# A change to a kernel

A Trainium2 kernel in raw Bass. Each change is traced through the code before it is run; then its result is given, and at the end why.

## The inputs

The reference program's inputs, by name, type and shape:

~~~text
x: float32 [8, 512, 256]
ctx_1024: float32 [8, 1024, 256]
L0_xattn_cos: float32 [1024, 32]
L0_xattn_sin: float32 [1024, 32]
L0_xattn_ln_lat_g: float32 [256]
L0_xattn_ln_lat_b: float32 [256]
L0_xattn_ln_ctx_g: float32 [256]
L0_xattn_ln_ctx_b: float32 [256]
L0_xattn_Wq: float32 [256, 1024]
L0_xattn_Wkv: float32 [256, 2048]
L0_xattn_Wo: float32 [1024, 256]
L0_xattn_bo: float32 [256]
L0_ffn_shared_up: float32 [1, 256, 1024]
L0_ffn_shared_down: float32 [1, 1024, 256]
L0_ffn_routed_up: float32 [8, 256, 1024]
L0_ffn_routed_down: float32 [8, 1024, 256]
L0_ffn_router_w: float32 [256, 8]
~~~

## The kernel

This version passes the check below. Parts that the changes do not touch are left out, as marked.

~~~python
from contextlib import ExitStack
import concourse.bass as bass
from concourse import mybir
F32 = mybir.dt.float32
F32R = mybir.dt.float32r
I32 = mybir.dt.int32
ALU = mybir.AluOpType
ACT = mybir.ActivationFunctionType
AX = mybir.AxisListType
P = 128
ZERO = 368
EPS = 1e-5
# ... lines 13 to 17 left out
        self.B, self.N, self.D = x.shape
        self.S = ctx.shape[1]
        self.HD = 2 * cos.shape[1]
        self.INNER = Wq.shape[1]
        self.PAIRS = self.INNER // P
        self.KD = self.D // P
# ... lines 24 to 29 left out
def prepare(nc, sh, x, ctx_in, cos, sin, lat_g, lat_b, ctx_g, ctx_b, Wq, Wkv, Wo, wpack, ctxT, latT, keep):
    KD, KT, QT, PAIRS, D, B = sh.KD, sh.KT, sh.QT, sh.PAIRS, sh.D, sh.B
    with ExitStack() as es:
        def sb(name, shape, dt=F32):
            return es.enter_context(nc.sbuf_tensor(name, shape, dt))
        def ps(name, shape, dt=F32):
            return es.enter_context(nc.psum_tensor(name, shape, dt))
        def sem(name):
            return es.enter_context(nc.semaphore(name))
        ident, cosT, sinT, wo, ones = keep["ident"], keep["cosT"], keep["sinT"], keep["wo"], keep["ones"]
# ... lines 40 to 55 left out
        s_tabin, s_wo, s_w = sem("s_tabin"), sem("s_wo"), [sem(f"s_w_{i}") for i in range(3)]
# ... lines 57 to 64 left out
        s_cin, s_xin = [sem(f"s_cin{i}") for i in range(2)], [sem(f"s_xin{i}") for i in range(2)]
# ... lines 66 to 78 left out
        def _(sp):
# ... lines 80 to 120 left out
        def _(pool):
            for i in range(2):
                pool.sem_inc(s_clo[i], 1)
# ... lines 124 to 130 left out
            pool.memset(keep["zero"][:], 0.0).then_inc(s_const, 1)
# ... lines 132 to 147 left out
        def _(v):
            v.sem_inc(s_xlo, 1)
# ... lines 150 to 162 left out
            def stats(src, st, mv, ve, tiles, s_stat, s_var, at):
# ... lines 164 to 172 left out
                v.tensor_tensor(ve[:], mv[:, :, 1], ve[:], ALU.add).then_inc(s_var, 1)
# ... lines 174 to 182 left out
            def two(h):
# ... lines 184 to 186 left out
                def shift_ctx(i):
                    v.wait_ge(s_crstd, 2 * h + i + 1)
                    v.scalar_tensor_tensor(T[i]["shift"][:], T[i]["mv"][:, :, 0], -1.0, T[i]["r"][:], ALU.mult, ALU.mult).then_inc(s_cshift, 1)
                def stats_x(i):
                    v.wait_ge(s_xin[i], 16 * h + 16)
# ... lines 192 to 218 left out
        def _(pe):
# ... lines 220 to 243 left out
        def _(act):
            act.wait_ge(s_tabT, 1)
            for n, dst in enumerate((cosT, sinT)):
                for k in range(2):
                    last = act.activation(dst[:, 512 * k:512 * k + 512], tp[2 * n + k][:].rearrange("p a b -> p (a b)"), ACT.Copy)
            last.then_inc(s_tab, 1)
            act.sem_inc(s_cfull, 1)
            act.sem_inc(s_xfull, 1)
            for t in range(3):
                act.wait_ge(s_w[t], 16)
                for k in range(KD):
                    act.activation(w_split[:, :, t, 0, k], w4[:, t, k], ACT.Copy).then_inc(s_hi, 1)
            act.wait_ge(s_tabin, 16 * 6)
            def scale_shift(full, split, k, cols, src, n):
                how = dict(bias=gb[:, n + 1, k:k + 1], scale=gb[:, n, k:k + 1])
                act.activation(full[:, k, cols], src[:].rearrange("p a b -> p (a b)"), ACT.Identity, **how)
                return act.activation(split[:, 0, k, cols], src[:].rearrange("p a b -> p (a b)"), ACT.Identity, **how)
            with act.Fori(0, B // 2) as h:
# ... lines 262 to 275 left out
                for i in range(2):
                    act.wait_ge(s_xlo, 2 * h + 1)
                    act.wait_ge(s_xout[i], 16 * h + 16)
# ... lines 279 to 285 stand in the diff
            return es.enter_context(nc.sbuf_tensor(name, shape, dt))
        def ps(name, shape, dt=F32):
            return es.enter_context(nc.psum_tensor(name, shape, dt))
        def sem(name):
            return es.enter_context(nc.semaphore(name))
        ident, cosT, sinT, wo, ones, logits = (keep[n] for n in ("ident", "cosT", "sinT", "wo", "ones", "logits"))
        STEPS = KT
# ... lines 293 to 310 stand in the diff
        ctxs = [sb(f"ctxs{i}", [P, 2, KD, HS], F32R) for i in range(2)]
        lats = sb("lats", [P, 2, KD, N], F32R)
        kT = sb("kT", [P, S])
        kT_swap = sb("kT_swap", [P, S])
        k_rope = sb("k_rope", [P, S])
        k_split = [sb(f"k_split{i}", [P, 2, S], F32R) for i in range(2)]
        v_nat = [sb(f"v_nat{i}", [P, KT, 2 * P]) for i in range(2)]
# ... lines 318 to 325 stand in the diff
        x_out = sb("x_out", [P, QT, D])
        xn = sb("xn", [P, QT, D])
        xn_T = sb("xn_T", [P, KD, N])
        xn_split = sb("xn_split", [P, 2, KD, N], F32R)
# ... lines 330 to 333 left out
        scores = [ps(f"scores{i}", [P, 2, N]) for i in range(2)]
        pv_ps = ps("pv_ps", [P, N])
        den_ps = ps("den_ps", [P, N])
        proj = [ps(f"proj{i}", [P, N]) for i in range(2)]
        s_w = [sem(f"s_w1{i}") for i in range(2)]
        s_wv = sem("s_wv")
        s_ctx, s_lat = [sem(f"s_ctx{i}") for i in range(2)], sem("s_lat")
        s_xin = sem("s_xin")
# ... lines 342 to 347 stand in the diff
        s_khi, s_klo = sem("s_khi"), sem("s_klo")
        s_qhi, s_qlo = sem("s_qhi"), sem("s_qlo")
        s_scores = sem("s_scores")
        s_exp = sem("s_exp")
        s_clip = sem("s_clip")
        s_pv = sem("s_pv")
# ... lines 354 to 363 stand in the diff
        s_start = sem("s_start")
        s_xnlo = sem("s_xnlo")
        s_lg, s_lgout = sem("s_lg"), sem("s_lgout")
        s_rw = sem("s_rw")
        s_out = sem("s_out")
# ... lines 369 to 379 stand in the diff
                sp.dma_start(w[i][:].rearrange("p a b k n -> p (a b k n)").bitcast(F32),
                             wpack[p, :, 0:4 * KD * P]).then_inc(s_w[i], 16)
            def load_ctx(b, half):
                src = ctxT[b].rearrange("p (a k n) -> p a k n", a=2, k=KD)[:, :, :, HS * half:HS * half + HS]
                sp.dma_start(ctxs[half][:].bitcast(F32), src).then_inc(s_ctx[half], 16)
            def load_lat(b):
                sp.dma_start(lats[:].rearrange("p a k n -> p (a k n)").bitcast(F32), latT[b]).then_inc(s_lat, 16)
# ... lines 387 to 389 left out
            load_w(0, 0)
            load_ctx(0, 0)
            load_ctx(0, 1)
            load_lat(0)
            load_w(1, 1)
            for p in range(PAIRS):
                half = slice(P * (p % 2), P * (p % 2) + P)
                sp.dma_start(wv[:, p // 2, :, :, half].bitcast(F32),
                             wpack[p, :, 4 * KD * P:].rearrange("p (a k n) -> p a k n", a=2, k=KD)).then_inc(s_wv, 16)
            with nc.allow_non_contiguous_dma(reason="one row to all partitions"):
                sp.dma_start(bo_bc[:], bo.rearrange("(a n) -> a n", a=1).broadcast_to((P, D))).then_inc(s_bo, 16)
# ... lines 401 to 406 stand in the diff
                sp.wait_ge(s_proj, 3 * i + 3)
                load_w(2 + i, i)
            def store_norm(to, n):
                sp.wait_ge(s_xn, n)
                sp.dma_start(xn_d[to].rearrange("(p t) d -> p t d", p=P), xn[:]).then_inc(s_xnout, 16)
                sp.wait_ge(s_start, n)
                sp.dma_start(start[to].rearrange("(p t) d -> p t d", p=P), x_out[:]).then_inc(s_out, 16)
# ... lines 414 to 437 stand in the diff
            sp.wait_ge(s_out, 16 * (B + 1))
            sp.wait_ge(s_xnout, 16 * (B + 2))
            sp.wait_ge(s_xnTout, 16 * (B + 2))
            sp.wait_ge(s_lat, 16 * (B + 1))
            for i in range(2):
                sp.wait_ge(s_ctx[i], 16 * (B + 1))
                sp.wait_ge(s_w[i], 16 * (2 + B * PAIRS // 2))
        @block.gpsimd
        def _(pool):
            flat = xs.rearrange("r n d -> (r n d)").rearrange("(c p z) -> c p z", p=P, z=ZERO)
# ... lines 448 to 460 stand in the diff
            for i in range(2):
# ... lines 462 to 478 stand in the diff
            pe.sem_inc(s_pv, PROBS)
# ... lines 480 to 486 left out
            def project(i, to, which, rows):
                products(proj[to][:], lambda a, k: w[i][:, which, a, k],
                         lambda m, k: rows[:, m, k]).then_inc(s_proj, 1)
            def project_v(duo, vbank, to):
                for t in range(2):
                    tile = slice((2 * (vbank % 2) + t) * P, (2 * (vbank % 2) + t + 1) * P)
                    last = products(proj[to][:, 256 * t:256 * t + 256], lambda a, k: ctxs[vbank // 2][:, a, k, tile],
                                    lambda m, k: wv[:, duo, m, k])
                last.then_inc(s_proj, 1)
            def score(i, j):
                for n, (a, m) in enumerate(((0, 0), (0, 1), (1, 0))):
                    for head in range(2):
                        own = slice(64 * head, 64 * head + 64)
# ... lines 500 to 505 stand in the diff
            for i in range(2):
                pe.wait_ge(s_w[i], 16)
                for n in range(3):
                    if 3 * i + n >= 2:
                        pe.wait_ge(s_projout, 3 * i + n - 1)
                    project(i, (3 * i + n) % 2, n // 2, ctxs[n] if n < 2 else lats)
            pe.wait_ge(s_wv, 16 * PAIRS)
            for n in range(VBANKS):
                pe.wait_ge(s_projout, n + 5)
                project_v(0, n, n % 2)
            pe.wait_ge(s_klo, 1)
            pe.wait_ge(s_qlo, 1)
# ... lines 518 to 540 stand in the diff
                    if j < STEPS - 2:
                        score(p % 2, j + 2)
                    else:
# ... lines 544 to 607 stand in the diff
                act.activation(kT[:, 512 * half:512 * half + 512], proj[src][:], ACT.Copy).then_inc(s_projout, 1)
            def copy_q(i, src):
                act.activation(q_split[i][:, 0], proj[src][:], ACT.Copy).then_inc(s_qhi, 1)
                act.activation(qT[:], proj[src][:], ACT.Copy).then_inc(s_projout, 1)
# ... lines 612 to 622 stand in the diff
                        copy_k(n, (3 * i + n) % 2)
                    else:
                        copy_q(i, (3 * i + n) % 2)
            for n in range(VBANKS):
                act.wait_ge(s_proj, n + 7)
                copy_v(0, n, n % 2)
            for j in range(2):
                act.wait_ge(s_scores, j + 1)
                exponentiate(j)
            def copy_norm(k, src):
                act.activation(xn_split[:, 0, k], proj[src][:], ACT.Copy)
                act.activation(xn_T[:, k], proj[src][:], ACT.Copy).then_inc(s_projout, 1)
            def copy_logits(to, n):
                act.wait_ge(s_lg, n)
# ... lines 637 to 654 stand in the diff
                                act.wait_ge(s_rope, b * PAIRS + (p + 2))
# ... lines 656 to 662 stand in the diff
                                act.wait_ge(s_xnTout, b * 16 + 16)
# ... lines 664 to 692 stand in the diff
            def times_cos():
# ... lines 694 to 701 stand in the diff
                v.tensor_tensor(q_split[i][:, 1], qT[:], q_split[i][:, 0].bitcast(F32), ALU.subtract).then_inc(s_qlo, 1)
            for i in range(2):
                v.wait_ge(s_projout, 3 * i + 2)
# ... lines 705 to 719 stand in the diff
            v.wait_ge(s_bo, 16)
            def norm_stats(m):
                for t in range(QT):
                    last = v.bn_stats(n_stats[:, t], x_out[:, t])
# ... lines 724 to 730 left out
                v.tensor_tensor(n_var[:], n_mv[:, :, 1], n_var[:], ALU.add).then_inc(s_nvar, 1)
            def norm(m):
                v.wait_ge(s_nrstd, m)
                v.wait_ge(s_xnout, 16 * m)
                for t in range(QT):
                    last = v.tensor_scalar(xn[:, t], x_out[:, t], n_mv[:, t, 0:1], n_rstd[:, t:t + 1], ALU.subtract, ALU.mult)
                last.then_inc(s_xn, 1)
# ... lines 738 to 804 stand in the diff
def experts(nc, sh, start, xn_d, xnT, xs, ys, shared_up, shared_down, routed_up, routed_down, out, ffn):
    KD, QT, D, B, N, E, F = sh.KD, sh.QT, sh.D, sh.B, sh.N, sh.E, sh.F
    FT = F // P
    NT = B * QT
    TILES = sh.TILES
    LATE = 2
    HEAD = B - LATE
    with ExitStack() as es:
        def sb(name, shape, dt=F32):
            return es.enter_context(nc.sbuf_tensor(name, shape, dt))
        def sem(name):
            return es.enter_context(nc.semaphore(name))
# ... lines 817 to 820 left out
        xT = [sb(f"xT{i}", [P, 2, KD, N], F32R) for i in range(2)]
        rows = [sb(f"rows{i}", [P, QT, D]) for i in range(2)]
        hid = [sb(f"hid{i}", [P, N]) for i in range(2)]
        hid_split = [sb(f"hid_split{i}", [P, 2, N], F32R) for i in range(4)]
# ... lines 825 to 827 left out
        before = sb("before", [P, E, E])
        steps_n = sb("steps_n", [P, E, E])
        tile_no = sb("tile_no", [P, TILES, E - 1])
        probs = sb("r_probs", [P, NT, E])
# ... lines 832 to 837 left out
        n_tiles, ends, base, count = sb("r_nt", [P, E]), sb("r_ends", [P, E]), sb("r_base", [P, E]), sb("r_cnt", [P, E])
# ... lines 839 to 878 left out
        s_out = sem("f_out")
# ... lines 880 to 882 left out
        def _(sp):
# ... lines 884 to 893 left out
            def load_rows(r, i):
                src = xn_d[HEAD + r - TILES] if isinstance(r, int) and r >= TILES else xs[r]
                sp.dma_start(rows[i][:], src.rearrange("(p t) d -> p t d", p=P)).then_inc(s_rows[i], 16)
            def load_shared(b, i):
                sp.dma_start(xT[i][:].rearrange("p a k n -> p (a k n)").bitcast(F32), xnT[b]).then_inc(s_shT[i], 16)
            sp.sem_inc(s_yout, 16)
# ... lines 900 to 936 left out
            with sp.Fori(0, B // 2) as h:
                for i in range(2):
                    b = h * 2 + i
                    sp.wait_ge(s_comb, b + 1)
                    sp.dma_start(out[b].rearrange("(p t) d -> p t d", p=P), acc[:, bass.ds(b * QT, QT)]).then_inc(s_out, 16)
            sp.wait_ge(s_out, 16 * B)
        @block.gpsimd
        def _(pool):
# ... lines 945 to 1008 left out
        def _(pe):
# ... lines 1010 to 1072 left out
        def _(act):
# ... lines 1074 to 1091 left out
            def body(T, u, r, nxt, n, k):
# ... lines 1093 to 1102 left out
                if batch_of(T, r) is None:
                    act.wait_ge(s_dn, FT * T + FT)
                    act.wait_ge(s_yout, 16 * r + 16)
                    act.activation(y_sb[:], yp[:], ACT.Copy).then_inc(s_y, 1)
            tiles(act, body)
        @block.vector
        def _(v):
            step = [0]
            def then(ins):
                step[0] += 1
                ins.then_inc(s_r, 1)
                v.wait_ge(s_r, step[0])
# ... lines 1115 to 1178 left out
            def split_rows(r, u, T, i):
                bank = tp[i % 2][:].rearrange("p a b -> p (a b)")
# ... lines 1181 to 1183 left out
                if i < 2:
                    v.tensor_copy(xT[u][:, 0, i], bank).then_inc(s_xhi, 1)
# ... lines 1186 to 1202 left out
            def body(T, u, r, nxt, n, k):
# ... lines 1204 to 1206 left out
                for f in () if by_gpsimd else range(2, FT + (0 if nxt is None else 2)):
# ... lines 1208 to 1212 left out
                    if isinstance(r, int) and (r, f) in COMBINE:
                        combine(COMBINE.index((r, f)))
                b = batch_of(T, r)
                if b is not None:
                    v.wait_ge(s_dn, FT * T + FT)
                    part = acc[:, bass.ds(b * QT, QT)]
                    v.tensor_tensor(part, yp[:], part, ALU.add).then_inc(s_y, 1)
# ... lines 1220 to 1226 left out
def build(nc, x, ctx_1024, cos, sin, lat_g, lat_b, ctx_g, ctx_b, Wq, Wkv, Wo, bo,
          shared_up, shared_down, routed_up, routed_down, router_w, out):
    sh = Shapes(x, ctx_1024, cos, Wq, routed_up)
    KD, PAIRS, B, N, D = sh.KD, sh.PAIRS, sh.B, sh.N, sh.D
    def dram(name, shape):
        return nc.dram_tensor(name, shape, F32, kind="Internal").ap()
    wpack = dram("wpack", (PAIRS, P, 3 * 2 * KD * P))
    ctxT = dram("ctx_parts", (B, P, 2 * KD * sh.S))
    latT = dram("lat_parts", (B, P, 2 * KD * N))
    start = dram("result_start", (B, N, D))
    xn_d = dram("normed", (B, N, D))
# ... lines 1238 to 1243 stand in the diff
        ident = sb("ident", [P, P])
        logits = sb("logits", [P, B * sh.QT, sh.E])
        with ExitStack() as es1:
            def sb1(name, shape, dt=F32):
                return es1.enter_context(nc.sbuf_tensor(name, shape, dt))
# ... lines 1249 to 1255 stand in the diff
        "L0_xattn_ln_ctx_g", "L0_xattn_ln_ctx_b", "L0_xattn_Wq", "L0_xattn_Wkv", "L0_xattn_Wo", "L0_xattn_bo",
        "L0_ffn_shared_up", "L0_ffn_shared_down", "L0_ffn_routed_up", "L0_ffn_routed_down", "L0_ffn_router_w"]
def kernel(**inputs):
# ... lines 1259 to 1263 left out
    for name in _INS:
        a = np.ascontiguousarray(inputs[name])
        arrays[name] = a
        args.append(nc.dram_tensor(name, a.shape, mybir.dt.from_np(a.dtype), kind="ExternalInput").ap())
    out = nc.dram_tensor("out", inputs["x"].shape, F32, kind="ExternalOutput").ap()
    build(nc, *args, out)
    return run_bass_kernel_spmd(nc, [arrays], core_ids=[0]).results[0]["out"]
~~~

## The check

Each version is built for the chip and then run in the instruction-level simulator with its race detector on. The run must end, and the outputs must be finite and agree with the reference within bounds. A version can fail by a data race, a semaphore race, a deadlock, NaN or inf, wrong values, a read of memory that it has not written, or a refusal by the build. The simulator fills memory that was never written with NaN and refuses most reads of bytes that still belong to an earlier tile. The race detector takes semaphore waits and drains, with what follows from them, as order. Queue order serves between TensorE's matmuls and transposes, except in the row-tile case below; on another engine it does not order a compute instruction's write after an earlier compute instruction's read, whatever the distance. It also counts as data races, when nothing orders them, two engines on one PSUM bank and 32-partition quadrant, reads included; two matmuls from different row tiles of one tiling mode into one bank and quadrant; and two Pool instructions in which different Q7 cores both read or both write the same 16 partitions, the cores being counted from each operand's start partition. A wait on an engine's compute instruction covers its earlier compute instructions. Most reads of SBUF or PSUM bytes last written under another tensor's name are refused, padding included.

## Change 1, to the kernel above

~~~diff
--- before.py
+++ after.py
@@ -279,7 +279,7 @@
                     for k in range(KD):
                         act.wait_ge(s_xtr, 4 * h + 2 * i + k + 1)
                         scale_shift(T[i]["xfull"], lat_split[i], k, slice(0, sh.N), tp[4 + k], 2).then_inc(s_xfull, 1)
-def attend(nc, sh, x, bo, router_w, wpack, ctxT, latT, start, xn_d, xnT, xs, keep):
+def attend(nc, sh, x, bo, router_w, wpack, ctxT, latT, start, xn_d, xnT, xs, den_d, rden_d, keep):
     KD, KT, QT, PAIRS, D, B, N, S, HD, E = sh.KD, sh.KT, sh.QT, sh.PAIRS, sh.D, sh.B, sh.N, sh.S, sh.HD, sh.E
     with ExitStack() as es:
         def sb(name, shape, dt=F32):
@@ -293,18 +293,33 @@
         PROBS = 4
         DUOS = PAIRS // 2
         VBANKS = KT // 2
-        USES = [(("k", 0), ("k", 1), ("v", 0), ("v", 1), ("q", 0))] * PAIRS
-        USE_STEP = [(0, 1, 2, 3, 5)] * PAIRS
-        NORM = 3
-        USES[NORM] += (("t", 0), ("t", 1))
-        USE_STEP[NORM] = (0, 1, 2, 3, 4, 5, 6)
+        HALF = PAIRS // 2
+        NORM = 4
+        Y_SLOT = {1: 2, 2: 3, 5: 0, 6: 1}
+        PLAN = []
+        for p in range(PAIRS):
+            uses = [(0, "k", 0), (1, "k", 1), (2, "v", 0), (4, "v", 1), (6, "q", 0)]
+            if p in Y_SLOT:
+                uses.append((5, "y", Y_SLOT[p]))
+            if p == NORM:
+                uses += [(3, "t", 0), (5, "t", 1)]
+            PLAN.append(sorted(uses))
         FIRST = 2 * 3 + VBANKS
-        BATCH_USES = sum(len(u) for u in USES) + 2
+        BATCH_USES = sum(len(u) for u in PLAN)
+        BATCH_ACT = BATCH_USES - len(Y_SLOT)
         assert BATCH_USES % 2 == 0
         def uses_before(b, p):
-            return b * BATCH_USES + (FIRST + sum(len(u) for u in USES[:p]))
+            return b * BATCH_USES + (FIRST + sum(len(u) for u in PLAN[:p]))
+        def by_act(uses):
+            return sum(kind != "y" for _, kind, _ in uses)
+        def act_before(b, p, i=0):
+            return b * BATCH_ACT + (FIRST + sum(by_act(u) for u in PLAN[:p]) + by_act(PLAN[p][:i] if p < PAIRS else []))
+        def nth(p, kind, n):
+            return [u[1:] for u in PLAN[p]].index((kind, n))
         def bank(p, i):
-            return (FIRST + sum(len(u) for u in USES[:p]) + i) % 2
+            return (FIRST + sum(len(u) for u in PLAN[:p]) + i) % 2
+        def y_before(b, p):
+            return b * len(Y_SLOT) + sum(q < p for q in Y_SLOT)
         w = [sb(f"w{i}", [P, 2, 2, KD, P], F32R) for i in range(2)]
         wv = sb("wv", [P, DUOS, 2, KD, 2 * P], F32R)
         HS = S // 2
@@ -318,8 +333,11 @@
         qT = sb("qT", [P, N])
         q_split = [sb(f"q_split{i}", [P, 2, N], F32R) for i in range(2)]
         probs = [sb(f"probs{i}", [P, 2, N]) for i in range(PROBS)]
-        p_sum = sb("p_sum", [P, 2, N])
-        u_sb = sb("u_sb", [P, N])
+        p_sum = [sb(f"p_sum{i}", [P, 2, N]) for i in range(2)]
+        u_sb = [sb(f"u_sb{i}", [P, N]) for i in range(2)]
+        den_sb = sb("den_sb", [P, N // 2])
+        den8 = sb("den8", [P, 8])
+        rden8 = sb("rden8", [P, 8])
         rden = sb("rden", [P, N])
         o = sb("o", [P, PAIRS, N])
         x_in = sb("x_in", [P, QT, D])
@@ -342,6 +360,7 @@
         s_bo = sem("s_bo")
         s_proj = sem("s_proj")
         s_projout = sem("s_projout")
+        s_yev = sem("s_yev")
         s_swap = sem("s_swap")
         s_cos, s_sin = sem("s_cos"), sem("s_sin")
         s_rope = sem("s_rope")
@@ -354,10 +373,13 @@
         s_add = sem("s_add")
         s_u = sem("s_u")
         s_den = sem("s_den")
-        s_rden = sem("s_rden")
+        s_dencp = sem("s_dencp")
+        s_dena, s_denb = sem("s_dena"), sem("s_denb")
+        s_recip = sem("s_recip")
+        s_denc, s_rden = sem("s_denc"), sem("s_rden")
         s_o = sem("s_o")
         s_bias = sem("s_bias")
-        s_x1 = sem("s_x1")
+        s_last = sem("s_last")
         s_zeroed = sem("s_zeroed")
         s_nstat, s_nvar, s_nrstd = sem("s_nstat"), sem("s_nvar"), sem("s_nrstd")
         s_xn = sem("s_xn")
@@ -369,11 +391,10 @@
         s_xnout, s_xnTout = sem("s_xnout"), sem("s_xnTout")
         s_zero = sem("s_zero")
         block = es.enter_context(nc.Block())
-        def batches(eng, slot, tail):
+        def batches(eng, slot):
             with eng.Fori(0, B) as b:
                 for p in range(PAIRS):
                     slot(b, p)
-                tail(b)
         @block.sync
         def _(sp):
             def load_w(p, i):
@@ -401,6 +422,9 @@
                 sp.dma_start(rw[:], router_w.rearrange("(k p) e -> p k e", p=P)).then_inc(s_rw, 16)
             sp.sem_inc(s_xnout, 16)
             sp.sem_inc(s_xnTout, 16)
+            sp.sem_inc(s_dena, 16)
+            sp.sem_inc(s_denc, 16)
+            sp.sem_inc(s_rden, 32)
             for i in range(2):
                 sp.wait_ge(s_projout, 3 * i + 2)
                 exchange()
@@ -414,24 +438,40 @@
             def store_parts(to, n):
                 sp.wait_ge(s_xnlo, n)
                 sp.dma_start(xnT[to], xn_split[:].rearrange("p a k n -> p (a k n)").bitcast(F32)).then_inc(s_xnTout, 16)
+            def spread_den(n):
+                sp.wait_ge(s_dencp, n)
+                sp.dma_start(den_d, den_sb[0:P:32, :]).then_inc(s_dena, 16)
+                sp.wait_ge(s_dena, 16 * n + 16)
+                sp.dma_start(den8[:], den_d.rearrange("c (r e) -> (c r) e", e=8)).then_inc(s_denb, 16)
+            def spread_rden(n):
+                sp.wait_ge(s_recip, n)
+                sp.dma_start(rden_d.rearrange("c (r e) -> (c r) e", e=8), rden8[:]).then_inc(s_denc, 16)
+                sp.wait_ge(s_denc, 16 * n + 16)
+                for head in range(2):
+                    row = rden_d[2 * head:2 * head + 2].rearrange("(a c) n -> a (c n)", a=1)
+                    sp.dma_start(rden[64 * head:64 * head + 64], row.broadcast_to((64, N))).then_inc(s_rden, 16)
             def slot(b, p):
-                sp.wait_ge(s_projout, uses_before(b, p) + 2)
+                sp.wait_ge(s_projout, act_before(b, p, 2))
                 exchange()
                 if p == PAIRS - 3:
                     load_ctx((b + 1) % B, 0)
-                    sp.wait_ge(s_proj, uses_before(b, p) + 4)
+                if p == 0:
+                    sp.wait_ge(s_yev, y_before(b, 0) + 1)
+                    sp.dma_start(x_in[:], x[b].rearrange("(p t) d -> p t d", p=P)).then_inc(s_xin, 16)
+                spread_den(b * PAIRS + (p + 1))
+                if p == PAIRS - 3:
+                    sp.wait_ge(s_proj, uses_before(b, p) + nth(p, "v", 1) + 1)
                     load_ctx((b + 1) % B, 1)
-                sp.wait_ge(s_proj, uses_before(b, p) + 5)
-                load_w((p + 4) % PAIRS, p % 2)
-                if p == PAIRS - 3:
-                    load_lat((b + 1) % B)
-                if p == 0:
-                    sp.dma_start(x_in[:], x[b].rearrange("(p t) d -> p t d", p=P)).then_inc(s_xin, 16)
                 if p == NORM:
                     store_norm((b + (B - 1)) % B, b + 1)
                 if p == NORM + 1:
                     store_parts((b + (B - 1)) % B, b + 1)
-            batches(sp, slot, lambda b: None)
+                sp.wait_ge(s_proj, uses_before(b, p) + nth(p, "q", 0) + 1)
+                load_w((p + 4) % PAIRS, p % 2)
+                if p == PAIRS - 3:
+                    load_lat((b + 1) % B)
+                spread_rden(b * PAIRS + (p + 1))
+            batches(sp, slot)
             store_norm(B - 1, B + 1)
             store_parts(B - 1, B + 1)
             sp.wait_ge(s_rw, 16)
@@ -448,13 +488,18 @@
             PARTS = flat.shape[0] // B
             assert PARTS * B == flat.shape[0] and PARTS <= PAIRS
             pool.memset(neg_half[:], -0.5)
+            for i in range(2):
+                pool.memset(p_sum[i][:], 1.0)
+                pool.memset(u_sb[i][:], 0.0)
+            pool.memset(rden[:], 1.0)
+            pool.memset(o[:], 0.0)
             pool.memset(x_out[:], 0.0).then_inc(s_zeroed, 1)
             pool.wait_ge(s_zeroed, 1)
             def rstd(n):
                 pool.wait_ge(s_nvar, n)
                 pool.tensor_tensor(n_rstd[:], n_var[:], neg_half[:], ALU.pow).then_inc(s_nrstd, 1)
-            def low_norm(first):
-                pool.wait_ge(s_projout, first + 2)
+            def low_norm(copied):
+                pool.wait_ge(s_projout, copied)
                 pool.tensor_tensor(xn_split[:, 1], xn_T[:], xn_split[:, 0].bitcast(F32), ALU.subtract).then_inc(s_xnlo, 1)
             def times_sin():
                 pool.tensor_tensor(kT_swap[:], kT_swap[:], sinT[:], ALU.mult).then_inc(s_sin, 1)
@@ -462,17 +507,17 @@
                 pool.wait_ge(s_swap, 64 * (i + 1))
                 times_sin()
             def slot(b, p):
+                if p == NORM - 1:
+                    rstd(b + 1)
                 pool.wait_ge(s_swap, b * (64 * PAIRS) + 64 * (p + 3))
                 times_sin()
                 if p < PARTS:
                     pool.dma_start(flat[b * PARTS + p], keep["zero"][:]).then_inc(s_zero, 16)
-                if p == NORM - 2:
-                    rstd(b + 1)
                 if p == NORM:
-                    low_norm(uses_before(b, p) + 5)
-            batches(pool, slot, lambda b: None)
+                    low_norm(act_before(b, p, nth(p, "t", 1) + 1))
+            batches(pool, slot)
             rstd(B + 1)
-            low_norm(uses_before(B, 0))
+            low_norm(act_before(B, 0) + KD)
             pool.wait_ge(s_zero, 16 * flat.shape[0])
         @block.tensor
         def _(pe):
@@ -500,6 +545,13 @@
                         last = pe.matmul(scores[j % 2][:, head], k_split[i][own, a, j * P:(j + 1) * P],
                                          q_split[i][own, m], start=n == 0, stop=n == 2)
                 last.then_inc(s_scores, 1)
+            def project_out(y, to):
+                pairs, i = ((0, HALF) if y < 2 else (HALF, PAIRS)), y % 2
+                for p in range(*pairs):
+                    for t in range(2):
+                        last = pe.matmul(proj[to][:, 256 * t:256 * t + 256], o[:, p, (2 * i + t) * P:(2 * i + t + 1) * P],
+                                         wo[:, p], start=p == pairs[0] and t == 0, stop=p == pairs[1] - 1, skip_group_check=True)
+                last.then_inc(s_proj, 1)
             for half in range(2):
                 pe.wait_ge(s_ctx[half], 16)
             pe.wait_ge(s_lat, 16)
@@ -518,23 +570,27 @@
             for j in range(2):
                 score(0, j)
             pe.wait_ge(s_rw, 16)
+            pe.wait_ge(s_zeroed, 1)
             def transpose_norm(k, to, n):
                 pe.wait_ge(s_xn, n)
                 for t in range(QT):
                     last = pe.transpose(proj[to][:, t * P:(t + 1) * P], xn[:, t, k * P:(k + 1) * P], ident[:])
                 last.then_inc(s_proj, 1)
-            def route(ready, pairs_before):
-                pe.wait_ge(s_projout, ready)
-                pe.wait_ge(s_rden, pairs_before)
+            def route(copied, dens):
+                pe.wait_ge(s_projout, copied)
+                if dens is None:
+                    pe.wait_ge(s_last, 1)
+                else:
+                    pe.wait_ge(s_dencp, dens)
                 for t in range(QT):
                     for k in range(KD):
                         last = pe.matmul(den_ps[:, t * E:(t + 1) * E], xn_T[:, k, t * P:(t + 1) * P], rw[:, k],
                                          start=k == 0, stop=k == KD - 1)
                 last.then_inc(s_lg, 1)
             def slot(b, p):
-                first = uses_before(b, p)
+                first, G = uses_before(b, p), p * STEPS
                 def ahead(j):
-                    pe.wait_ge(s_exp, b * (PAIRS * STEPS) + (p * STEPS + j + 1))
+                    pe.wait_ge(s_exp, b * (PAIRS * STEPS) + (G + j + 1))
                     if j == STEPS - 2:
                         pe.wait_ge(s_klo, b * PAIRS + (p + 2))
                         pe.wait_ge(s_qlo, b * PAIRS + (p + 2))
@@ -544,64 +600,79 @@
                         score((p + 1) % 2, j + 2 - STEPS)
                 def projections(j):
                     if p == NORM + 1 and j == 4:
-                        route(first, b * PAIRS + (p + 1))
-                    if j not in USE_STEP[p]:
-                        return
-                    i = USE_STEP[p].index(j)
-                    kind, n = USES[p][i]
-                    if i == 0:
-                        pe.wait_ge(s_w[p % 2], b * (16 * PAIRS // 2) + 16 * (p // 2 + 2))
-                    if p == PAIRS - 2 and kind == "k":
-                        pe.wait_ge(s_ctx[n], b * 16 + 32)
-                    if p == PAIRS - 2 and kind == "q":
-                        pe.wait_ge(s_lat, b * 16 + 32)
-                    pe.wait_ge(s_projout, first + (i - 1))
-                    if kind == "t":
-                        transpose_norm(n, bank(p, i), b + 1)
-                    elif kind == "v":
-                        project_v((p // 2 + 1) % DUOS, 2 * (p % 2) + n, bank(p, i))
-                    else:
-                        project(p % 2, bank(p, i), 0 if kind == "k" else 1, ctxs[n] if kind == "k" else lats)
+                        route(act_before(b, p), b * PAIRS + (p + 2))
+                    for i, (step, kind, n) in enumerate(PLAN[p]):
+                        if step != j:
+                            continue
+                        to = bank(p, i)
+                        if i == 0:
+                            pe.wait_ge(s_w[p % 2], b * (16 * PAIRS // 2) + 16 * (p // 2 + 2))
+                        if p == PAIRS - 2 and kind == "k":
+                            pe.wait_ge(s_ctx[n], b * 16 + 32)
+                        if p == PAIRS - 2 and kind == "q":
+                            pe.wait_ge(s_lat, b * 16 + 32)
+                        if i > 0:
+                            pe.wait_ge(s_projout, act_before(b, p, i - 1))
+                        else:
+                            pe.wait_ge(s_projout, act_before(b, p) - 1)
+                        if (PLAN[p][i - 2] if i >= 2 else PLAN[p - 1][i - 2])[1] == "y":
+                            pe.wait_ge(s_yev, y_before(b, p) + 1)
+                        if kind == "t":
+                            transpose_norm(n, to, b + 1)
+                        elif kind == "y":
+                            pe.wait_ge(s_o, b * PAIRS + (p + 1))
+                            project_out(n, to)
+                        elif kind == "v":
+                            project_v((p // 2 + 1) % DUOS, 2 * (p % 2) + n, to)
+                        else:
+                            project(p % 2, to, 0 if kind == "k" else 1, ctxs[n] if kind == "k" else lats)
                 def weigh(j):
-                    pe.wait_ge(s_clip, b * (PAIRS * STEPS) + (p * STEPS + j + 1))
+                    pe.wait_ge(s_clip, b * (PAIRS * STEPS) + (G + j + 1))
                     if j == 0:
                         pe.wait_ge(s_u, b * PAIRS + (p + 1))
-                        pe.wait_ge(s_projout, first)
+                        pe.wait_ge(s_projout, act_before(b, p))
                     for head in range(2):
                         cols = P * (p % 2) + 64 * head
                         last = pe.matmul(pv_ps[64 * head:64 * head + 64], v_nat[p // 2 % 2][:, j, cols:cols + 64],
                                          probs[j % PROBS][:, head], start=j == 0, stop=j == STEPS - 1)
                     last.then_inc(s_pv, 1)
-                for j in range(STEPS):
-                    ahead(j)
-                    projections(j)
-                    weigh(j)
-                pe.wait_ge(s_add, b * (PAIRS * STEPS) + (p * STEPS + STEPS + PROBS))
-                pe.wait_ge(s_rden, b * PAIRS + (p + 1))
-                if p == NORM + 1:
-                    pe.wait_ge(s_lgout, b + 1)
-                for head in range(2):
-                    last = pe.matmul(den_ps[64 * head:64 * head + 64], ones[:], p_sum[:, head], start=True, stop=True)
-                last.then_inc(s_den, 1)
-            def tail(b):
-                for i in range(2):
-                    out = proj[bank(PAIRS, i)]
-                    pe.wait_ge(s_projout, uses_before(b, PAIRS) + (i - 1))
-                    for p in range(PAIRS):
-                        if p == PAIRS - 1:
-                            pe.wait_ge(s_o, b * PAIRS + (PAIRS + 1))
-                        for t in range(2):
-                            last = pe.matmul(out[:, 256 * t:256 * t + 256], o[:, p, (2 * i + t) * P:(2 * i + t + 1) * P],
-                                             wo[:, p], start=p == 0 and t == 0, stop=p == PAIRS - 1, skip_group_check=True)
-                    last.then_inc(s_proj, 1)
-            batches(pe, slot, tail)
+                def sums_of_before():
+                    pe.wait_ge(s_add, b * (PAIRS * STEPS) + (G + PROBS))
+                    pe.wait_ge(s_dencp, b * PAIRS + (p + 1))
+                    if p == NORM + 2:
+                        pe.wait_ge(s_lgout, b + 1)
+                    for c in range(4):
+                        last = pe.matmul(den_ps[32 * c:32 * c + 32, 0:N // 2], ones[:, 0:32],
+                                         p_sum[(p + 1) % 2][:, c // 2, (N // 2) * (c % 2):(N // 2) * (c % 2) + N // 2],
+                                         start=True, stop=True)
+                    last.then_inc(s_den, 1)
+                for j in range(0, STEPS, 2):
+                    for t in (j, j + 1):
+                        ahead(t)
+                    for t in (j, j + 1):
+                        projections(t)
+                    for t in (j, j + 1):
+                        weigh(t)
+                    if j == 0:
+                        sums_of_before()
+            batches(pe, slot)
+            pe.wait_ge(s_add, B * (PAIRS * STEPS) + PROBS)
+            pe.wait_ge(s_dencp, B * PAIRS + 1)
+            for head in range(2):
+                last = pe.matmul(den_ps[64 * head:64 * head + 64], ones[:], p_sum[(PAIRS - 1) % 2][:, head], start=True, stop=True)
+            last.then_inc(s_den, 1)
+            for i in range(2):
+                pe.wait_ge(s_projout, act_before(B, 0) - 1 + i)
+                pe.wait_ge(s_o, B * PAIRS + 2)
+                project_out(2 + i, bank(0, i))
             for k in range(KD):
-                pe.wait_ge(s_projout, uses_before(B, 0) + (k - 1))
+                pe.wait_ge(s_yev, y_before(B, 0) + 1 + k + 1)
                 transpose_norm(k, bank(0, k), B + 1)
-            route(uses_before(B, 0) + 2, B * PAIRS + 1)
+            route(act_before(B, 0) + KD, None)
         @block.scalar
         def _(act):
             act.sem_inc(s_u, 1)
+            act.sem_inc(s_dencp, 1)
             def exponentiate(j):
                 act.activation(probs[j % PROBS][:], scores[j % 2][:], ACT.Exp, scale=float(HD) ** -0.5).then_inc(s_exp, 1)
             def copy_k(half, src):
@@ -612,11 +683,14 @@
             def copy_v(i, vbank, src):
                 act.activation(v_nat[i][:, 2 * vbank:2 * vbank + 2].rearrange("p t n -> p (t n)"),
                                proj[src][:], ACT.Copy).then_inc(s_projout, 1)
+            def high_k(i):
+                act.activation(k_split[i][:, 0], k_rope[:], ACT.Copy).then_inc(s_khi, 1)
             for i in range(2):
                 for n in range(3):
                     act.wait_ge(s_proj, 3 * i + n + 1)
                     if i == 1 and n == 0:
                         act.wait_ge(s_rope, 1)
+                        high_k(0)
                     if i == 1 and n == 2:
                         act.wait_ge(s_qlo, 1)
                     if n < 2:
@@ -637,18 +711,17 @@
                 act.activation(logits[:, bass.ds(to * QT, QT)], den_ps[:, 0:QT * E].rearrange("p (t e) -> p t e", e=E),
                                ACT.Copy).then_inc(s_lgout, 1)
             def slot(b, p):
-                first = uses_before(b, p)
-                for j in range(STEPS):
-                    g = p * STEPS + j + 2
+                first, G = uses_before(b, p), p * STEPS
+                def exp_ahead(j):
+                    g = G + j + 2
                     act.wait_ge(s_scores, b * (PAIRS * STEPS) + (g + 1))
                     act.wait_ge(s_pv, b * (PAIRS * STEPS) + (g + 1))
                     act.wait_ge(s_add, b * (PAIRS * STEPS) + (g + 1))
                     exponentiate(g % STEPS)
-                    if p == NORM + 1 and j == 4:
-                        copy_logits((b + (B - 1)) % B, b + 1)
-                    if j in USE_STEP[p]:
-                        i = USE_STEP[p].index(j)
-                        kind, n = USES[p][i]
+                def evict(j):
+                    for i, (step, kind, n) in enumerate(PLAN[p]):
+                        if step != j or kind == "y":
+                            continue
                         act.wait_ge(s_proj, first + i + 1)
                         if kind == "k":
                             if n == 0:
@@ -656,7 +729,7 @@
                             copy_k(n, bank(p, i))
                         elif kind == "q":
                             act.wait_ge(s_qlo, b * PAIRS + (p + 2))
-                            act.wait_ge(s_scores, b * (PAIRS * STEPS) + (p * STEPS + STEPS))
+                            act.wait_ge(s_scores, b * (PAIRS * STEPS) + (G + STEPS))
                             copy_q(p % 2, bank(p, i))
                         elif kind == "t":
                             if n == 0:
@@ -664,29 +737,35 @@
                             copy_norm(n, bank(p, i))
                         else:
                             if n == 0:
-                                act.wait_ge(s_pv, b * (PAIRS * STEPS) + (p * STEPS + PROBS))
+                                act.wait_ge(s_pv, b * (PAIRS * STEPS) + (G + PROBS))
                             copy_v((p // 2 + 1) % 2, 2 * (p % 2) + n, bank(p, i))
-                act.wait_ge(s_pv, b * (PAIRS * STEPS) + (p * STEPS + STEPS + PROBS))
+                for j in range(0, STEPS, 2):
+                    for t in (j, j + 1):
+                        exp_ahead(t)
+                    if j == 2:
+                        act.wait_ge(s_den, b * PAIRS + (p + 1))
+                        act.wait_ge(s_dena, 16 * PAIRS * b + 16 * p + 16)
+                        act.activation(den_sb[:], den_ps[:, 0:N // 2], ACT.Copy).then_inc(s_dencp, 1)
+                    if p == NORM + 1 and j == 4:
+                        copy_logits((b + (B - 1)) % B, b + 1)
+                    for t in (j, j + 1):
+                        evict(t)
+                    if j == 0:
+                        act.wait_ge(s_rope, b * PAIRS + (p + 2))
+                        act.wait_ge(s_scores, b * (PAIRS * STEPS) + (G + 2))
+                        high_k((p + 1) % 2)
+                act.wait_ge(s_pv, b * (PAIRS * STEPS) + (G + STEPS + PROBS))
                 act.wait_ge(s_o, b * PAIRS + (p + 1))
-                act.activation(u_sb[:], pv_ps[:], ACT.Copy).then_inc(s_u, 1)
-            def tail(b):
-                for i in range(2):
-                    act.wait_ge(s_proj, uses_before(b, PAIRS) + (i + 1))
-                    if i == 0:
-                        act.wait_ge(s_out, b * 16 + 16)
-                    act.activation(x_out[:, 2 * i:2 * i + 2].rearrange("p t d -> p (t d)"),
-                                   proj[bank(PAIRS, i)][:], ACT.Copy).then_inc(s_projout, 1)
-            batches(act, slot, tail)
+                act.activation(u_sb[p % 2][:], pv_ps[:], ACT.Copy).then_inc(s_u, 1)
+            batches(act, slot)
             act.wait_ge(s_xnTout, 16 * (B + 1))
             for k in range(KD):
-                act.wait_ge(s_proj, uses_before(B, 0) + k + 1)
+                act.wait_ge(s_proj, uses_before(B, 0) + 2 + k + 1)
                 copy_norm(k, bank(0, k))
             copy_logits(B - 1, B + 1)
         @block.vector
         def _(v):
             v.sem_inc(s_add, PROBS)
-            v.sem_inc(s_rden, 1)
-            v.sem_inc(s_o, 1)
             def clip(j):
                 pr = probs[j % PROBS][:]
                 v.tensor_scalar(pr, pr, EXP_LO, EXP_HI, ALU.max, ALU.min).then_inc(s_clip, 1)
@@ -694,8 +773,6 @@
                 v.tensor_tensor(k_rope[:], kT[:], cosT[:], ALU.mult).then_inc(s_cos, 1)
             def add_rope():
                 v.tensor_tensor(k_rope[:], k_rope[:], kT_swap[:], ALU.add).then_inc(s_rope, 1)
-            def high_k(i):
-                v.tensor_copy(k_split[i][:, 0], k_rope[:]).then_inc(s_khi, 1)
             def low_k(i):
                 v.tensor_tensor(k_split[i][:, 1], k_rope[:], k_split[i][:, 0].bitcast(F32), ALU.subtract).then_inc(s_klo, 1)
             def low_q(i):
@@ -705,15 +782,15 @@
                 if i == 1:
                     v.wait_ge(s_klo, 1)
                 times_cos()
-                v.wait_ge(s_projout, 3 * i + 3)
-                low_q(i)
+                if i == 0:
+                    v.wait_ge(s_projout, 3)
+                    low_q(0)
                 v.wait_ge(s_sin, i + 1)
                 v.wait_ge(s_cos, i + 1)
                 add_rope()
-                v.wait_ge(s_rope, i + 1)
-                high_k(i)
-                v.wait_ge(s_khi, i + 1)
-                low_k(i)
+                if i == 0:
+                    v.wait_ge(s_khi, 1)
+                    low_k(0)
             for j in range(2):
                 v.wait_ge(s_exp, j + 1)
                 clip(j)
@@ -738,67 +815,95 @@
             def add_norm(m):
                 v.wait_ge(s_xn, m)
                 v.tensor_tensor(x_out[:], x_out[:], xn[:], ALU.add).then_inc(s_start, 1)
+            def out_part(y, src):
+                part = x_out[:, 2 * (y % 2):2 * (y % 2) + 2].rearrange("p t d -> p (t d)")
+                base = x_in[:, 2 * (y % 2):2 * (y % 2) + 2].rearrange("p t d -> p (t d)") if y < 2 else part
+                v.tensor_tensor(part, proj[src][:], base, ALU.add).then_inc(s_yev, 1)
             v.wait_ge(s_zeroed, 1)
+            v.sem_inc(s_yev, 1)
             def slot(b, p):
-                first, n = uses_before(b, p), b * PAIRS
+                n, G = b * PAIRS, p * STEPS
                 def clip_ahead(j):
-                    v.wait_ge(s_exp, b * (PAIRS * STEPS) + (p * STEPS + j + 3))
+                    v.wait_ge(s_exp, b * (PAIRS * STEPS) + (G + j + 3))
                     clip((j + 2) % STEPS)
                 def add_up(j):
-                    g = b * (PAIRS * STEPS) + (p * STEPS + j + 2)
+                    g = b * (PAIRS * STEPS) + (G + j + 1)
+                    to = p_sum[p % 2][:]
                     v.wait_ge(s_clip, g)
-                    if j == 0:
-                        v.tensor_tensor(p_sum[:], probs[0][:], probs[1][:], ALU.add).then_inc(s_add, 2)
+                    if j == 1:
+                        v.wait_ge(s_dencp, n + (p + 1))
+                        v.tensor_tensor(to, probs[0][:], probs[1][:], ALU.add).then_inc(s_add, 2)
                     else:
                         v.wait_ge(s_add, g - 1 + PROBS)
-                        v.tensor_tensor(p_sum[:], p_sum[:], probs[(j + 1) % PROBS][:], ALU.add).then_inc(s_add, 1)
-                for j in range(STEPS):
-                    if j < STEPS - 2:
-                        clip_ahead(j)
-                        add_up(j)
-                    elif j == STEPS - 2:
-                        add_up(j)
-                        clip_ahead(j)
+                        v.tensor_tensor(to, to, probs[j % PROBS][:], ALU.add).then_inc(s_add, 1)
+                def multiply_out():
+                    q = (p - 2) % PAIRS
+                    v.wait_ge(s_rden, 32 * PAIRS * b + 32 * (p + 1))
+                    v.wait_ge(s_u, n + (p + 1))
+                    if q == 0:
+                        v.wait_ge(s_proj, uses_before(b, 0))
+                    if q == HALF:
+                        v.wait_ge(s_proj, uses_before(b, 3))
+                    v.tensor_tensor(o[:, q], u_sb[p % 2][:], rden[:], ALU.mult).then_inc(s_o, 1)
+                for t in range(4):
+                    if t == 0:
+                        add_up(1)
                     else:
-                        clip_ahead(j)
-                    if j == 2:
-                        v.wait_ge(s_projout, first + 2)
+                        add_up(2 * t)
+                        add_up(2 * t + 1)
+                    clip_ahead(2 * t)
+                    clip_ahead(2 * t + 1)
+                    if t == 0:
+                        v.wait_ge(s_projout, act_before(b, p))
+                        v.wait_ge(s_scores, b * (PAIRS * STEPS) + (G + 2))
+                        low_q((p + 1) % 2)
+                        multiply_out()
+                    elif t == 1:
+                        v.wait_ge(s_khi, n + (p + 2))
+                        low_k((p + 1) % 2)
+                    elif t == 2:
+                        v.wait_ge(s_projout, act_before(b, p, 2))
+                        v.wait_ge(s_klo, n + (p + 2))
                         times_cos()
-                    elif j == 4:
+                    else:
+                        v.wait_ge(s_denb, 16 * PAIRS * b + 16 * (p + 1))
+                        v.wait_ge(s_denc, 16 * PAIRS * b + 16 * (p + 1))
+                        v.reciprocal(rden8[:], den8[:]).then_inc(s_recip, 1)
+                        if p in Y_SLOT:
+                            i = nth(p, "y", Y_SLOT[p])
+                            v.wait_ge(s_proj, uses_before(b, p) + i + 1)
+                            v.wait_ge(s_yev, y_before(b, p) + 1)
+                            if Y_SLOT[p] == 0:
+                                v.wait_ge(s_bias, b + 1)
+                                v.wait_ge(s_out, 16 * b + 16)
+                            out_part(Y_SLOT[p], bank(p, i))
                         v.wait_ge(s_sin, n + (p + 3))
                         v.wait_ge(s_cos, n + (p + 3))
                         add_rope()
-                    elif j == 5:
-                        v.wait_ge(s_rope, n + (p + 3))
-                        v.wait_ge(s_scores, b * (PAIRS * STEPS) + (p * STEPS + STEPS))
-                        high_k(p % 2)
-                    elif j == 6:
-                        v.wait_ge(s_khi, n + (p + 3))
-                        low_k(p % 2)
-                        v.wait_ge(s_projout, first + 5)
-                        low_q(p % 2)
-                    if p == NORM - 2 and j == 1:
+                    if p == NORM - 1 and t == 0:
+                        v.wait_ge(s_yev, y_before(b, p) + 1)
                         norm_stats(b + 1)
-                    if p == NORM - 1 and j == 1:
+                    if p == NORM - 1 and t == 2:
                         norm(b + 1)
-                    if p == NORM - 1 and j == 3:
+                    if p == NORM and t == 0:
                         add_norm(b + 1)
-                    if p == 1 and j == 5:
+                    if p == 1 and t == 2:
                         v.wait_ge(s_xin, b * 16 + 16)
                         v.tensor_tensor(x_in[:], x_in[:], bo_bc[:].unsqueeze(1).broadcast_to((P, QT, D)), ALU.add).then_inc(s_bias, 1)
-                v.wait_ge(s_den, n + (p + 1))
-                v.reciprocal(rden[:], den_ps[:]).then_inc(s_rden, 1)
-                v.wait_ge(s_rden, n + (p + 2))
-                v.wait_ge(s_u, n + (p + 2))
-                if p == 0:
-                    v.wait_ge(s_proj, uses_before(b, 0))
-                v.tensor_tensor(o[:, p], u_sb[:], rden[:], ALU.mult).then_inc(s_o, 1)
-            def tail(b):
-                v.wait_ge(s_projout, uses_before(b, PAIRS) + 2)
-                v.wait_ge(s_bias, b + 1)
-                v.tensor_tensor(x_out[:], x_out[:], x_in[:], ALU.add).then_inc(s_x1, 1)
-            batches(v, slot, tail)
-            v.wait_ge(s_x1, B)
+            batches(v, slot)
+            v.wait_ge(s_rden, 32 * PAIRS * B + 32)
+            v.wait_ge(s_u, B * PAIRS)
+            v.tensor_tensor(o[:, PAIRS - 2], u_sb[(PAIRS - 2) % 2][:], rden[:], ALU.mult).then_inc(s_o, 1)
+            v.wait_ge(s_den, B * PAIRS + 1)
+            v.wait_ge(s_o, B * PAIRS + 1)
+            v.reciprocal(rden[:], den_ps[:]).then_inc(s_last, 1)
+            v.wait_ge(s_last, 1)
+            v.wait_ge(s_u, B * PAIRS + 1)
+            v.tensor_tensor(o[:, PAIRS - 1], u_sb[(PAIRS - 1) % 2][:], rden[:], ALU.mult).then_inc(s_o, 1)
+            for i in range(2):
+                v.wait_ge(s_proj, uses_before(B, 0) + i + 1)
+                out_part(2 + i, bank(0, i))
+            v.wait_ge(s_yev, y_before(B, 0) + 3)
             norm_stats(B + 1)
             norm(B + 1)
             add_norm(B + 1)
@@ -1238,6 +1343,8 @@
     xnT = dram("normedT", (B, P, 2 * KD * N))
     xs = dram("sorted_rows", (sh.TILES, N, D))
     ys = dram("sorted_results", (sh.TILES, N, D))
+    den_d = dram("den_rows", (4, N // 2))
+    rden_d = dram("rden_rows", (4, N // 2))
     with ExitStack() as es:
         def sb(name, shape, dt=F32):
             return es.enter_context(nc.sbuf_tensor(name, shape, dt))
@@ -1249,7 +1356,7 @@
             keep = dict(ident=ident, logits=logits, cosT=sb1("cosT", [P, sh.S]), sinT=sb1("sinT", [P, sh.S]),
                         wo=sb1("wo", [P, PAIRS, D]), ones=sb1("ones", [P, sh.HD]), zero=sb1("zero", [P, ZERO]))
             prepare(nc, sh, x, ctx_1024, cos, sin, lat_g, lat_b, ctx_g, ctx_b, Wq, Wkv, Wo, wpack, ctxT, latT, keep)
-            attend(nc, sh, x, bo, router_w, wpack, ctxT, latT, start, xn_d, xnT, xs, keep)
+            attend(nc, sh, x, bo, router_w, wpack, ctxT, latT, start, xn_d, xnT, xs, den_d, rden_d, keep)
         ffn = dict(ident=ident, acc=sb("acc", [P, B * sh.QT, D]), logits=logits)
         experts(nc, sh, start, xn_d, xnT, xs, ys, shared_up, shared_down, routed_up, routed_down, out, ffn)
 _INS = ["x", "ctx_1024", "L0_xattn_cos", "L0_xattn_sin", "L0_xattn_ln_lat_g", "L0_xattn_ln_lat_b",
~~~

### Trace

1. The diff by hunk.
- `attend`/`build`: adds DRAM `den_d`, `rden_d`, each (4, N//2).
- Plan: `USES` becomes `PLAN`; adds `act_before`, `nth`, `y_before`; `proj` banks.
- Buffers: `p_sum` and `u_sb` doubled; `den_sb`, `den8`, `rden8` new.
- Semaphores: `s_yev`, `s_dencp`, `s_dena`, `s_denb`, `s_recip`, `s_denc`, `s_last` new; `s_x1` gone.
- `batches`: `tail` removed.
- SP: initial increments; `spread_den`, `spread_rden`; reordered slot.
- Pool: memsets of `p_sum`, `u_sb`, `rden`, `o`; moved `rstd`, `low_norm`.
- PE: `project_out`, `sums_of_before` into `den_ps`, paired steps, new epilogue.
- ACT: `high_k` moved here; copy `den_ps` to `den_sb`; `evict`; `u_sb[p % 2]`.
- DVE: `multiply_out` two pairs late, `out_part`, reordered slot and epilogue.

2. Plan sizes. The constants implied by the code are taken as PAIRS=8, KT=8, N=512, S=1024, KD=2, QT=4, D=256. FIRST = 6+4 = 10. PLAN has 8·5+4+2 = 46 uses, which is even, and BATCH_ACT = 42. `act_before(0,0,2)` = 10+2 = 12. In slot 0 the uses are (0,k,0),(1,k,1),(2,v,0),(4,v,1),(6,q,0). Banks start at FIRST%2 = 0 and alternate. Slot 1 has the y use at step 5 between v1 and q, and the use after the next waits `s_yev`. The counts close.

3. Legality of the denominator path. `sums_of_before` writes `den_ps[32c:32c+32, 0:256]` from `ones[:, 0:32]`: K=128, M=32, 256 columns, one bank, a column tile per quadrant. Each matmul has `start=True`, and the PSUM page states that a zero region is the bank times the quadrants written, so the four groups do not clear one another. `den_sb[0:P:32, :]` is 4 rows by 256 and matches `den_d`. `den_d.rearrange("c (r e) -> (c r) e", e=8)` is 128 by 8 and matches `den8`. `rden_d[2*head:2*head+2]` gives 512 values, and c//2 is the head. Shapes close.

4. Who writes `p_sum` before slot 0 reads it? At b=0,p=0 `sums_of_before` reads `p_sum[1]`, which no `add_up` has filled. Pool runs `pool.memset(p_sum[i][:], 1.0)` and then `s_zeroed`, and PE has `pe.wait_ge(s_zeroed, 1)`. Pool instructions before the incrementing one are covered. `u_sb`, `rden` and `o` are ordered the same way by the DVE wait `v.wait_ge(s_zeroed, 1)`. Closed. `den_sb` has no memset in the list, so its first writer must be found.

5. Writers of `den_sb`. The only one is ACT at `j == 2`: `act.wait_ge(s_den, ...)`, `act.wait_ge(s_dena, 16 * PAIRS * b + 16 * p + 16)`, then `act.activation(den_sb[:], den_ps[:, 0:N // 2], ACT.Copy).then_inc(s_dencp, 1)`. ACT also begins with `act.sem_inc(s_dencp, 1)`. So `s_dencp` is 1 before any copy, 2 after slot 0's copy, and p+2 after slot p's copy (b=0).

6. Consumers of that count.
- PE `sums_of_before`, slot p: wait p+1, the copy of slot p-1, freeing `den_ps`. At p=0 the initial 1 serves. Right.
- DVE `add_up(1)`, slot p: wait p+1; `p_sum[p%2]` was read in slot p-1. Right.
- `route` at p=5: wait p+2 = 7, slot 5's own copy. Right.
- SP `spread_den(b * PAIRS + (p + 1))`: `sp.wait_ge(s_dencp, n)` with n = p+1. That is the copy of slot p-1, and at p=0 it is the initial increment alone.

7. Does anything else hold SP's first `sp.dma_start(den_d, den_sb[0:P:32, :])` behind the copy? In slot 0 SP waits `s_projout` ≥ 12. ACT reaches 12 in `evict(0)`, `evict(1)`, which stand in the pair j=0. ACT must then pass `s_rope`, run `high_k(1)`, and run `exp_ahead(2)` and `exp_ahead(3)` before the copy. SP then calls `exchange()`, whose body is left out; its other calls show its waits placed before it. `s_yev` ≥ 0+1 is met by DVE's initial increment. `s_dencp` ≥ 1 is met by ACT's. No printed wait orders the read after the copy.

8. Timing of slot 0. By the ScalarE page an activation costs roughly 0.2 µs plus 0.83 ns per element. Two exponentials over 1024 elements and `high_k` over 1024 therefore take about 3 µs before the copy, besides the waits on scores and on rope. SP has only a few DMA issues between the same `s_projout` value and the den read. Issue takes tens of ns each, so the DMA reads `den_sb` before the first copy. Those bytes have not been written under the name `den_sb`: they hold NaN fill or bytes of a tensor of `prepare`.

9. The same pair is also a race. ACT's copy in slot p waits `s_dena` ≥ 16p+16, which with the initial 16 covers the stores of slots 0..p-1. The store of slot p waits only for the copy of slot p-1. In a middle trip, p=3: the store needs `s_dencp` ≥ 4 (copy of slot 2), and the copy of slot 3 needs `s_dena` ≥ 64 (stores of slots 0..2). Store 3 and copy 3 touch `den_sb` with nothing ordering them. Last trip, b=B-1, p=7: store waits 8B, the final copy makes 8B+1; the same gap.

10. The values would be late as well. Slot p multiplies pair p-2 by `rden` stored in slot p-1, meant to come from copy p-1, which sums pair p-2. With the store one copy behind, it would be pair p-3 whenever the store goes first.

11. Remaining chain. `s_recip` has no initial value, and `spread_rden(p+1)` follows reciprocal p. `s_denc` starts at 16 and DVE waits 16(p+1), so `rden8` is overwritten after its previous store. `s_rden` starts at 32, and two broadcasts add 32; slot 1 waits 64, both. Slot 2's pair cannot start before `s_recip` reaches 2, after that multiply. `den8` is overwritten by SP only after `s_recip` of the previous slot through `spread_rden`. These close.

12. `o` reuse. Slot p=2 writes q=0 after `s_proj` ≥ `uses_before(b,0)`; slot 6 writes q=4 after `uses_before(b,3)`, which includes slots 1 and 2, the readers of pairs 4..7. For q=0 the readers were slots 5 and 6 of the earlier batch. Closed. `x_out` part 0 waits `s_out` 16b+16 at slot 5, after `store_norm` in slot 4. Closed.

13. Weighing. The wait in `spread_den` is one short of the count, because `s_dencp` begins at 1. First met is slot 0's DMA reading `den_sb` before any write to it; the unordered store and copy on `den_sb` come next, at ACT's write, and could be what the race detector names. Wrong values in `rden` would follow. The forecast is a failure by a read of memory never written, with the data race on the same bytes as the nearest rival.

Verdict before the run: it reads memory that it has not written, or goes out of bounds (chance of passing: 3 in 100).

### Result

The version failed with a data race.

~~~text
RaceCondition: Single-core race (core 0)
WRITE(den_sb) without proper synchronization with prior op READ(den_sb) that updates s_dena to 32, but this WRITE only waited on s_dena >= 0. The prior op is SDMA packets on HWDGE queue of SP (qSPDynamicHW) engines 0,1,2,3 (#73 on engine 0).
Prior Instruction I-874 :  SP DMACopy wait:S[s_dencp]>=R[SP_tmp_871] out=[dt.float32@den_rows_set:[[256, 4], [1, 256]]] in=[dt.float32@den_sb_set:[[8192, 4], [1, 256]]] queue=qSPDynamicHW mode=Copy oob_is_err=True cce_op=AluOpType.bypass single_packet=False ant_dge_precooked=False  update:S[s_dena]+=16
Current Instruction I-2948 : ACT Activation wait:S[s_dena]>=R[Activation_tmp_2945] out=[dt.float32@den_sb_set:[[256, 128], [1, 256]]] in=[dt.float32@den_ps_set:[[512, 128], [1, 256]], 0, 1, 0] func=ActivationFunctionType.Copy  update:S[s_dencp]++1
~~~

## Trying a fix

Step 9 found this fault. The message's store I-874 raises `s_dena` to 32, as slot 0's does, while ACT's copy I-2948 writes `den_sb`. The repair must make each store await its own slot's copy, count `n + 1` in `spread_den`; the other counts already close.

~~~diff
--- before.py
+++ after.py
@@ -440,5 +440,5 @@
                 sp.dma_start(xnT[to], xn_split[:].rearrange("p a k n -> p (a k n)").bitcast(F32)).then_inc(s_xnTout, 16)
             def spread_den(n):
-                sp.wait_ge(s_dencp, n)
+                sp.wait_ge(s_dencp, n + 1)
                 sp.dma_start(den_d, den_sb[0:P:32, :]).then_inc(s_dena, 16)
                 sp.wait_ge(s_dena, 16 * n + 16)
~~~

Slot p's store now follows slot p's copy, and the next copy waits for that store through `s_dena`, so both directions on `den_sb` are ordered. The last store asks for 8B + 1, which ACT reaches. The new risk is deadlock, but the copy needs only earlier SP slots and this slot's `exchange`. A fault hidden behind the first race, in the reordered slots or left-out lines, is the larger risk. Chance of passing: 81 in 100.

The patched version passed the check.

The pass confirms that the race on `den_sb` is gone and that no deadlock or second fault shows in the simulator; the patched version was not run on a chip. The patch cures the fault and gives up no part of the change. The forecast's "this slot's `exchange`" is false: `high_k` waits for `s_rope` `b * PAIRS + (p + 2)`, which DVE reaches in slot p-1, or before its loop for the first slot.

## Why change 1 failed

The rule comes from the check: ACT's write must be ordered after the DMA's earlier read of the same bytes by semaphore waits or drains, with what follows from them, and no wait here counts that read. Before the change there was no `den_sb`; DVE read `den_ps` itself, after `s_den`, in `v.reciprocal(rden[:], den_ps[:])`.

A chip would be harmed. The Trainium skill's architecture page says that engines run in parallel and synchronize only through semaphores. The early store can send unwritten bytes, or later the denominators of the wrong pair.

The trace in hindsight. Step 13 went wrong in its ranking. Steps 8 and 9 had both consequences of the same wait, and step 13 put "a read of memory never written" first. It assumed that a DMA of unwritten `den_sb` bytes stops the run at once. The message names no such read as the failure. The run reported the copy's write instead, with the store as the prior operation, which agrees with step 8's order. Step 8 also rested on timing, while step 9's missing order holds on every schedule; on that ground the race belonged first.

The early read is no separate fault: the patched version has neither, since `n + 1` removes both.

Step 11's bound on slot 2's pair holds but is not the one needed. The pair that could overwrite `rden` under slot 1's multiply is slot 1's own, and that pair waits for `s_recip` 2; slot 2's waits for 3. The conclusion stands.

To carry over. When a semaphore is given an initial increment to free its first writer, check that each consumer of the data written in this round waits one round's increments higher (here one count) than the consumers that only need the previous round, or is ordered after the write by another wait. If one short wait yields both an early read and an unordered pair, rank the unordered pair first, since it does not depend on timing.
